# A change to a kernel

A Trainium2 kernel in Tile. Each change is traced through the code before it is run; then its result is given, and at the end why.

## The inputs

The reference program's inputs, by name, type and shape:

~~~text
L0_attn_x: float32 [2, 1024, 128]
L0_attn_Wq: float32 [128, 128]
L0_attn_Wk: float32 [128, 128]
L0_attn_Wv: float32 [128, 128]
L0_attn_Wo: float32 [128, 128]
L0_attn_Wd: float32 [1, 128]
L0_attn_bd: float32 [1]
L0_attn_out_scale: float32 [1]
L0_ffn_routers: float32 [4, 128, 16]
L0_ffn_W1: float32 [16, 128, 512]
L0_ffn_W2: float32 [16, 512, 128]
L1_attn_W_ctrl: float32 [128, 864]
L1_attn_b_ctrl: float32 [864]
L1_attn_W_block: float32 [64, 2, 2]
L1_attn_qconv_w: float32 [128, 4]
L1_attn_kconv_w: float32 [128, 4]
L1_attn_vconv_w: float32 [128, 4]
L1_attn_rms_m_w: float32 [8]
L1_attn_rms_v_w: float32 [128]
L1_attn_W_out: float32 [256, 128]
L1_attn_b_out: float32 [128]
L1_ffn_router_w: float32 [8, 128]
L1_ffn_router_b: float32 [8]
L1_ffn_expert_w: float32 [8, 128, 128]
L1_ffn_expert_b: float32 [8, 128]
~~~

## The kernel

This version passes the check below. Parts that the changes do not touch are left out, as marked.

~~~python
import math
from contextlib import ExitStack
import concourse.bass as bass
import concourse.tile as tile
from concourse import mybir
from concourse.masks import make_identity
from concourse._compat import with_exitstack
F32 = mybir.dt.float32
F16 = mybir.dt.float16
I32 = mybir.dt.int32
AF = mybir.ActivationFunctionType
ALU = mybir.AluOpType
# ... lines 13 to 15 left out
PE = mybir.EngineType.PE
ACT = mybir.EngineType.Activation
DVE = mybir.EngineType.DVE
POOL = mybir.EngineType.Pool
SP = mybir.EngineType.SP
P = 128
NB = 2
T = 1024
NT = NB * T // P
# ... lines 25 to 31 left out
TABLE = {AF.Sqrt: "sqrt_and_others", AF.Sigmoid: "sigmoid_and_others", AF.Silu: "silu_and_others", AF.Sin: "silu_and_others", AF.Tanh: "silu_and_others", AF.Ln: "natural_log_exp_and_others", AF.Exp: "natural_log_exp_and_others"}
class Net:
# ... lines 34 to 41 left out
    def constants(self):
        nc, cp = self.nc, self.const
        self.ident = cp.tile([P, P], F32, name="ident")
        make_identity(nc, self.ident)
# ... lines 46 to 50 left out
        nc.gpsimd.affine_select(out=tri, in_=ones, pattern=[[1, P]], compare_op=ALU.is_gt,
                                fill=0.0, base=0, channel_multiplier=-1)
# ... lines 53 to 65 left out
        nc.gpsimd.affine_select(out=low, in_=ones, pattern=[[-1, P]], compare_op=ALU.is_gt,
                                fill=0.0, base=0, channel_multiplier=1)
# ... lines 68 to 71 left out
    def ps(self, shape, dt=F32, tag="mm", bufs=2, name=None):
        return self.pps.tile(shape, dt, name=name or tag, tag=tag, bufs=bufs)
    def attn0_load(self):
# ... lines 75 to 80 left out
        nc.sync.dma_start(bd, ins["bd"].unsqueeze(0).to_broadcast([P, 1]))
        osc = w["osc"] = pool.tile([P, 1], F32, name="osc")
        nc.sync.dma_start(osc, ins["out_scale"].unsqueeze(0).to_broadcast([P, 1]))
    def attn0_prepare(self):
        nc, pool, w = self.nc, self.apool, self.aw
        p0 = self.ps([P, P], tag="h", bufs=3)
        nc.tensor.transpose(p0, w["Wo"], self.ident)
# ... lines 88 to 94 left out
        ps = self.ps([P, P], tag="h", bufs=3)
# ... lines 96 to 99 left out
    def attn0_decay(self, ld):
        nc, pool, w = self.nc, self.apool, self.aw
        nc.vector.tensor_scalar(ld, ld, w["bd"], None, ALU.add)
        self.act(ld, ld, AF.Exp, scale=-1.0)
        nc.vector.tensor_scalar(ld, ld, 1.0, None, ALU.add)
        nc.vector.reciprocal(ld, ld)
        self.act(ld, ld, AF.Ln, bias=self.eps8)
        dist = pool.tile([P, T], F32, name="dist", tag="dist")
        nc.gpsimd.iota(dist.bitcast(I32), pattern=[[-1, T]], base=T - P - 1, channel_multiplier=1)
        nc.vector.tensor_scalar(dist, dist.bitcast(I32), 0.0, None, ALU.max)
        self.dist, self.ld = dist, ld
    def decay(self, b):
        nc, pool, dist, ld = self.nc, self.apool, self.dist, self.ld
        wts = []
        for i in range(8):
            wt = pool.tile([P, (i + 1) * P], F32, name=f"wt{i}", tag=f"wt{i}", bufs=2)
            self.act(wt, dist[:, (7 - i) * P:], AF.Exp, scale=ld[:, 8 * b + i:8 * b + i + 1])
            nc.gpsimd.tensor_tensor(wt[:, i * P:(i + 1) * P], wt[:, i * P:(i + 1) * P], self.low, ALU.mult)
            wts.append(wt)
        return wts
    def attn0_inputs(self, xnT):
        nc, pool = self.nc, self.apool
        v2 = self.v2 = pool.tile([P, NT, P], F32, name="v2")
        gT = self.gT = pool.tile([P, NB * T], F32, name="gT")
        for h in range(4):
# ... lines 125 to 128 left out
            nc.scalar.copy(v2[:, 4 * h:4 * h + 4, :], ps)
            ps = self.ps([P, 512], tag="h", bufs=3)
            nc.tensor.matmul(ps, self.aT, xnT[:, 512 * h:512 * (h + 1)], start=True, stop=True)
            nc.scalar.copy(gT[:, 512 * h:512 * (h + 1)], ps)
            yield
    def attn0(self, xnT, put, b, tb):
# ... lines 135 to 138 left out
        def scores(i):
            k = min(4, i + 1 - first)
            ps = self.ps([P, k * P], tag="h", bufs=3)
            s0 = b * T + i * P
            t0 = b * T + first * P
            nc.tensor.matmul(ps, self.gT[:, s0:s0 + P], xnT[:, t0:t0 + k * P], start=True, stop=True)
            pt[i] = pool.tile([P, k * P], F32, name="pt", tag="pt", bufs=2)
            nc.vector.tensor_tensor(pt[i], ps, self.wt[b][i][:, first * P:(first + k) * P], ALU.mult)
        scores(first)
        for i in range(first, 8):
# ... lines 149 to 151 left out
            for j in range(min(4, i + 1 - first)):
                nc.tensor.matmul(op[:, j, :], pt[i][:, j * P:(j + 1) * P], self.v2[:, 8 * b + i, :],
                                 start=(i == first and j == 0), stop=(i == 7),
                                 skip_group_check=True)
        put(b, tb, op)
    def load_experts(self):
# ... lines 158 to 166 left out
        def load(q):
            e = slice(2 * q, 2 * q + 2)
# ... lines 169 to 171 left out
    def route(self, st, G, lg, wout, slot, wprev=None):
# ... lines 173 to 175 left out
        def over_e(a):
            return a.unsqueeze(2).to_broadcast([P, G, E])
        def over_g(a):
            return a.unsqueeze(1).to_broadcast([P, G, E])
# ... lines 180 to 200 left out
        self.act(th, d, AF.Tanh, scale=-0.5)
# ... lines 202 to 205 left out
        for i in range(G):
            k = G - i
            nc.tensor.matmul(pre[:, i + 1:, :], self.ones16,
                             oh[:, i:i + 1, :].to_broadcast([P, k, E]),
# ... lines 210 to 226 left out
    def scatter(self, out, slots, rows, G, bound):
        tc, nc = self.tc, self.nc
        key = out.tensor.name
        for j in range(G):
# ... lines 231 to 233 left out
            if key in self.scattered:
                tc.declare_no_dep(i.ins, group=key, reason="other rows")
            tc.add_to_no_dep_group(key, i.ins)
            self.scattered.add(key)
# ... lines 238 to 243 left out
    def ffn0_slots(self):
# ... lines 245 to 248 left out
        self.slots = [self.dram.tile([NS * P, RW], F32, name=f"rows{l}") for l in range(NL)]
        self.result = self.dram.tile([NT * P, P], F32, name="result")
        self.zero = lambda l: (
            nc.sync.dma_start(self.slots[l].rearrange("(n p) r -> p n r", p=P), z.unsqueeze(1).to_broadcast([P, NS, RW]))
            if l < NL else
            nc.sync.dma_start(self.result.rearrange("(n p) r -> p n r", p=P), z[:, 0:P].unsqueeze(1).to_broadcast([P, NT, P])))
    def ffn0(self, xnT, rows0, normalised, between):
# ... lines 256 to 260 left out
        with tc.manual_schedule(engines={PE, ACT, DVE}):
            next(normalised)
            prepare = self.attn0_prepare()
            next(prepare)
            ld = self.apool.tile([P, NT], F32, name="ld")
            for g in range(4):
# ... lines 267 to 270 left out
                slot = self.small.tile([P, 4], I32, name="slot", tag="slot", bufs=3)
                r = rows0[:, 4 * g:4 * g + 4, :]
                route = self.route(st, 4, lg[:, :, 1:], r[:, :, 128], slot)
                next(route)
                nc.vector.tensor_copy(ld[:, 4 * g:4 * g + 4], lg[:, :, 0])
                next(normalised, None)
                next(prepare, None)
                for _ in route:
                    pass
                self.scatter(self.slots[0], slot, r, 4, NS * P)
                next(inputs)
            self.attn0_decay(ld)
            for _ in between(-1):
                pass
# ... lines 285 to 288 left out
    def ffn0_layer(self, l, fill):
# ... lines 290 to 293 left out
        g, xT, yp, hp, act = {}, {}, {}, {}, {}
        def enter(q):
# ... lines 296 to 301 left out
            xp = self.ps([P, 3 * P], tag="mm", name="xT")
            for j in range(3):
                nc.tensor.transpose(xp[:, j * P:(j + 1) * P], g[q][:, j, 0:P], self.ident)
            xT[q] = pool.tile([P, 3 * P], F32, name="xT", tag="xT", bufs=2)
            nc.vector.tensor_copy(xT[q], xp)
        def up(i):
            q, u = divmod(i, 4)
            e, mp = 2 * q + u // 2, u % 2
            c = slice((u // 2) * CAP, (u // 2 + 1) * CAP)
            hp = self.ps([P, 2, CAP], tag="h", bufs=3)
            for m in range(2):
                w = slice((2 * mp + m) * P, (2 * mp + m + 1) * P)
                nc.tensor.matmul(hp[:, m, :], self.w1[:, e, w], xT[q][:, c], start=True, stop=True)
            act[i] = pool.tile([P, 2, CAP], F32, name="a", tag="a", bufs=3)
            self.act(act[i], hp, AF.Silu)
        def down(i):
            q, u = divmod(i, 4)
            e, mp = 2 * q + u // 2, u % 2
            c = slice((u // 2) * CAP, (u // 2 + 1) * CAP)
# ... lines 321 to 325 left out
        def leave(q):
            gate = g[q][:, :, 128]
            yT = pool.tile([P, 3 * P], F32, name="yT", tag="yT", bufs=2)
            nc.scalar.copy(yT, yp[q])
# ... lines 330 to 332 left out
            if not last:
# ... lines 334 to 338 left out
                next(route)
# ... lines 340 to 344 left out
            rp = self.ps([P, 3, P], tag="mm", name="rowsp")
            for j in range(3):
                nc.tensor.transpose(rp[:, j, :], yT[:, j * P:(j + 1) * P], self.ident)
            yield
            yield
            for _ in route:
                pass
            nc.vector.tensor_tensor(rows[:, :, 0:P], rp, gate.unsqueeze(2).to_broadcast([P, 3, P]), ALU.mult)
# ... lines 353 to 359 left out
        for i in range(4 * Q):
# ... lines 361 to 366 left out
            if leaving:
                next(leaving, None)
            if u == 3:
                leaving = leave(q)
                next(leaving)
        for _ in leaving:
            next(fill, None)
        if not last:
            self.fullest(st, l + 1)
        for _ in fill:
            pass
    def act(self, out, in_, func, **kw):
        tc, nc = self.tc, self.nc
        def after(i, j):
            tc.add_manual_dep(i.ins, j.ins.name, mybir.DependencyInfo(mybir.DependencyClass.NoSync, mybir.DependencyReason.DATA),
                              reason="tables")
        key = TABLE[func]
        if key != self.tables[0]:
            load = nc.scalar.preload_act_table_set(key)
            for j in self.tables[2]:
                after(load, j)
            self.tables = (key, load, [])
        i = nc.scalar.activation(out, in_, func, **kw)
        after(i, self.tables[1])
        self.tables[2].append(i)
        return i
    def blocks(self, cp):
# ... lines 394 to 396 left out
        first = nc.gpsimd.affine_select(out=m, in_=ones3, pattern=[[-8, 16], [0, 8]], compare_op=ALU.is_ge,
                                fill=0.0, base=0, channel_multiplier=1)
# ... lines 399 to 401 left out
        nc.gpsimd.affine_select(out=m, in_=m, pattern=[[8, 16], [0, 8]], compare_op=ALU.is_ge,
                                fill=0.0, base=7, channel_multiplier=-1)
        self.block = m.rearrange("p h i -> p (h i)")
        self.nblock = cp.tile([P, P], F32, name="nblock")
        nc.vector.tensor_scalar(self.nblock, self.block, -1.0, None, ALU.mult)
        id3 = self.ident.rearrange("p (h i) -> p i h", h=16)
        u = self.unit = cp.tile([P, 8], F32, name="unit")
# ... lines 409 to 417 left out
        self.eps12 = col("eps12", 1e-12)
        self.eps6 = col("eps6", 1e-6)
# ... lines 420 to 427 left out
    def load_l1(self, pool, tmp):
# ... lines 429 to 438 left out
        for col, k in enumerate(("q", "k", "v")):
            put(col, 0, P, bcol[off[k]:off[k] + P].unsqueeze(1))
        for col, k in ((3, "a"), (4, "be")):
            put(col, 0, P, bcol[off[k]:off[k] + 16].unsqueeze(1).to_broadcast([16, 8]).rearrange("h (i o) -> h i o", o=1))
        for hb in range(2):
            put(5, 64 * hb, 64, bcol[off["ug"] + hb:off["ug"] + P:2].unsqueeze(1))
            put(6, 64 * hb, 64, bcol[off["cand"] + hb:off["cand"] + P:2].unsqueeze(1))
            put(9, 64 * hb, 64, bcol[off["ang"]:off["ang"] + 64].unsqueeze(1))
        g["conv"] = pool.tile([P, 3, 4], F32, name="convw")
        for i, k in enumerate(("qconv_w", "kconv_w", "vconv_w")):
# ... lines 449 to 456 left out
        for hb in range(2):
            s = slice(64 * hb, 64 * hb + 64)
# ... lines 459 to 461 left out
        nc.sync.dma_start(g["rm"], ins["rms_m_w"].unsqueeze(0).to_broadcast([16, 8]).rearrange("h (i o) -> h i o", o=1))
        g["ogb"] = pool.tile([1, P], F32, name="ogb")
        nc.sync.dma_start(g["ogb"], bcol[off["og"]:off["og"] + P].unsqueeze(0))
        g["bout"] = pool.tile([1, P], F32, name="bout")
        nc.sync.dma_start(g["bout"], ins["b_out"].unsqueeze(0))
# ... lines 467 to 469 left out
        nc.sync.dma_start(g["rb"], ins["router_b"].unsqueeze(0))
# ... lines 471 to 474 left out
    def prep_l1(self, pool):
# ... lines 476 to 486 left out
        for h in range(2):
            ps = self.ps([P, 4, P])
            for j in range(4):
                nc.tensor.transpose(ps[:, j, :], g["ew"][:, 4 * h + j, :], self.ident)
            nc.scalar.copy(ewT[:, 4 * h:4 * h + 4, :], ps)
        ps = self.ps([P, 8])
        nc.tensor.transpose(ps, g["rw"], self.ident[0:8, 0:8])
        rwT = g["rwT"] = pool.tile([P, 8], F32, name="rwT")
        nc.scalar.copy(rwT, ps)
        g["wuc"] = pool.tile([P, 2, P], F32, name="wuc")
        for i, key in enumerate(("ug", "cand")):
            nc.vector.tensor_copy(g["wuc"][:, i].rearrange("p (c n) -> p c n", c=2),
                                  W[:, off[key]:off[key] + P].rearrange("p (n c) -> p c n", c=2))
        g["rep"] = pool.tile([P, 2, 16, 8], F32, name="rep")
        for i, key in enumerate(("a", "be")):
            nc.vector.tensor_copy(g["rep"][:, i], W[:, off[key]:off[key] + 16].unsqueeze(2).to_broadcast([P, 16, 8]))
        for i, key in enumerate(("q", "k", "v")):
            if key not in self.PE_CONV:
                continue
            wt = g["taps_" + key] = pool.tile([P, 4, P], F32, name=f"taps_{key}")
            for j in range(4):
                nc.vector.tensor_scalar(wt[:, j, :], self.ident, g["conv"][:, i, j:j + 1], None, ALU.mult)
            ps = self.ps([P, 4, P])
            for j in range(4):
                nc.tensor.matmul(ps[:, j, :], self.ones, wt[:, j, :], start=True, stop=True)
            nc.vector.tensor_tensor(wt, ps, W[:, off[key]:off[key] + P].unsqueeze(1).to_broadcast([P, 4, P]), ALU.mult)
        cb = g["cb"] = pool.tile([P, 3, 4], F32, name="convb")
        cs = pool.tile([P, 3, 4], F32, name="convs")
        w = g["conv"]
        nc.vector.tensor_copy(cs[:, :, 0:1], w[:, :, 0:1])
        for j in range(1, 4):
            nc.vector.tensor_tensor(cs[:, :, j], cs[:, :, j - 1], w[:, :, j], ALU.add)
        nc.vector.tensor_tensor(cb[:, :, 3], cs[:, :, 3], g["b"][:, 0:3], ALU.mult)
        for t in range(3):
# ... lines 521 to 547 stand in the diff
        o = self.off[key]
        ps = self.ps([P, T], tag=f"t{b}", bufs=1)
# ... lines 550 to 555 stand in the diff
            d = 3 - j
            nc.vector.scalar_tensor_tensor(y[:, d:], ps[:, 0:T - d], w[:, i, j:j + 1], y[:, d:], ALU.mult, ALU.add)
        nc.vector.tensor_tensor(y[:, 0:3], y[:, 0:3], g["cb"][:, i, 0:3], ALU.add)
        yield
        self.act(y, y, AF.Silu)
# ... lines 561 to 578 stand in the diff
        H = 512
        r = pool.tile([P, 2, H], F32, name=f"{key}_{b}", tag=f"vec_{key}", bufs=2 if key == "c" else 1)
        for h in range(2):
            ps = self.ps([P, H])
            nc.tensor.matmul(ps, g["wuc"][:, i], xT[:, H * h:H * (h + 1)], start=True, stop=True)
            d = slice(64 * h, 64 * h + 64)
            for c in range(2):
                self.act(r[d, c], ps[64 * c:64 * c + 64, :], func, bias=g["b"][64 * c:64 * c + 64, 5 + i:6 + i])
        return r
    def vec_angles(self, b, xT, pool):
        nc, g = self.nc, self.l1
        H = 512
        ang = pool.tile([P, H], F32, name=f"ang_{b}", tag="vec_ang")
        ps = self.ps([P, H])
        for h in range(2):
            nc.tensor.matmul(ps[64 * h:64 * h + 64, :], g["W"][:, self.off["ang"]:self.off["ang"] + 64],
                             xT[:, H * h:H * (h + 1)], start=True, stop=True)
        nc.scalar.activation(ang, ps, AF.Identity, bias=g["b"][:, 9:10])
        t = pool.tile([P, H], F32, name="ang_n", tag="vec_t", bufs=2)
        magic = 12582912.0
        nc.vector.tensor_scalar(t, ang, 1.0 / (2 * math.pi), magic, ALU.mult, ALU.add)
        nc.vector.tensor_scalar(t, t, magic, None, ALU.subtract)
        yield
        hi = 6.28125
        nc.vector.scalar_tensor_tensor(ang, t, -hi, ang, ALU.mult, ALU.add)
        nc.vector.scalar_tensor_tensor(ang, t, -(2 * math.pi - hi), ang, ALU.mult, ALU.add)
# ... lines 605 to 608 left out
    def vec_sin(self, b, ang, t, pool):
# ... lines 610 to 613 left out
        self.act(ang, t, AF.Sin, scale=-1.0, bias=self.halfpi)
        return sa, ang
    def vec_scan(self, b, r, pool, v):
# ... lines 617 to 623 left out
        for j in range(2):
            a, b_ = wb[:, 2 * j:2 * j + 1], wb[:, 2 * j + 1:2 * j + 2]
            nb = nwb[:, 2 * j + 1:2 * j + 2]
            for i, (x, y, s) in enumerate(((ca, sa, nb), (sa, ca, b_))):
                nc.scalar.activation(m[:, i, j, :], x, AF.Copy, scale=a)
                nc.vector.scalar_tensor_tensor(m[:, i, j, :], y, s, m[:, i, j, :], ALU.mult, ALU.add)
                yield
                tt(m[:, i, j, :], m[:, i, j, :], r["u"][:, i], ALU.mult)
                yield
        for c in range(2):
            t = pool.tile([P, H], F32, name="vec_n", tag="vec_t", bufs=2)
            nc.scalar.activation(t, r["u"][:, c], AF.Copy, scale=-1.0, bias=1.0)
            tt(d[:, c, :], d[:, c, :], t, ALU.mult)
            yield
        def compose(z, m, d, L, C):
            def at(t_):
                return slice(t_, L * C, C)
            nc.vector.tensor_copy(z[:, :, 0:2, at(0)], m[:, :, :, at(0)])
            nc.vector.tensor_copy(z[:, :, 2, at(0)], d[:, :, at(0)])
            for s in range(1, C):
                p = [pool.tile([P, 2, 3, L], F32, name=f"vp{i}", tag=f"vp{i}_{L}", bufs=2) for i in range(2)]
                for i in range(2):
# ... lines 646 to 653 stand in the diff
        yield from compose(z1, m, d, 64, 8)
        e1 = z1[:, :, :, 7::8]
        z2 = pool.tile([P, 2, 3, 64], F32, name="vec_z2", tag="vec_z2")
        yield from compose(z2, e1[:, :, 0:2, :], e1[:, :, 2, :], 8, 8)
        e2 = z2[:, :, :, 7::8]
        z3 = pool.tile([P, 2, 3, 8], F32, name="vec_z3", tag="vec_z3")
        yield from compose(z3, e2[:, :, 0:2, :], e2[:, :, 2, :], 1, 8)
        def apply(out, z, st, tmp):
            tt(out, z[:, :, 0], st[:, 0:1].to_broadcast(out.shape), ALU.mult)
            tt(tmp, z[:, :, 1], st[:, 1:2].to_broadcast(out.shape), ALU.mult)
            tt(out, out, tmp, ALU.add)
            tt(out, out, z[:, :, 2], ALU.add)
        s3 = pool.tile([P, 2, 1], F32, name="vec_s3", tag="vec_s3")
        nc.vector.memset(s3, 0.0)
        nc.vector.tensor_copy(s3[64:P], z3[0:64, :, 2, 7:8])
        s2 = pool.tile([P, 2, 9], F32, name="vec_s2", tag="vec_s2")
        t2 = pool.tile([P, 2, 8], F32, name="vec_t2", tag="vec_t2")
        nc.vector.tensor_copy(s2[:, :, 0:1], s3)
        apply(s2[:, :, 1:9], z3, s3.to_broadcast([P, 2, 8]), t2)
        s1 = pool.tile([P, 2, 65], F32, name="vec_s1", tag="vec_s1")
        t1 = pool.tile([P, 2, 64], F32, name="vec_t1", tag="vec_t1")
        nc.vector.tensor_copy(s1[:, :, 0:1], s3)
        def grp(x, n, s):
            return x.rearrange("p c (n s) -> p c n s", s=s)
        zg = z2.rearrange("p c k (n s) -> p c k n s", s=8)
        for c in range(2):
            for k in range(2):
                o, sb = (s1[:, c, 1:65], t1[:, c])[k], s2[:, k, 0:8]
                tt(o.rearrange("p (n s) -> p n s", s=8), zg[:, c, k], sb.unsqueeze(2).to_broadcast([P, 8, 8]), ALU.mult)
        tt(s1[:, :, 1:65], s1[:, :, 1:65], t1, ALU.add)
        tt(s1[:, :, 1:65], s1[:, :, 1:65], z2[:, :, 2, :], ALU.add)
        yield
        t0 = m[:, 0]
        zg = z1.rearrange("p c k (n s) -> p c k n s", s=8)
        for c in range(2):
            for k in range(2):
                o, sb = (v[:, c], t0[:, c])[k], s1[:, k, 0:64]
                tt(o.rearrange("p (n s) -> p n s", s=8), zg[:, c, k], sb.unsqueeze(2).to_broadcast([P, 64, 8]), ALU.mult)
                yield
# ... lines 693 to 699 stand in the diff
        d = dict(b=b, x=pp[:, 0], z=pp[:, 1], pool=pool, zl=zl)
# ... lines 701 to 723 stand in the diff
    def delta_step(self, d, r, s):
        nc, pool, b = self.nc, d["pool"], d["b"]
        x, z = d["x"], d["z"]
        if s % 4 == 0:
            d["vx"] = d["vn"]
        nc.tensor.matmul(x[:, :, 0:8], self.block, d["vx"][:, s % 4], start=True, stop=False, skip_group_check=True)
        nc.tensor.matmul(x, self.nblock, d["pr"], start=False, stop=True, skip_group_check=True)
        za = pool.tile([P, 32, 16], F32, name="za", tag=f"za{b}", bufs=1)
        nc.gpsimd.tensor_tensor(za, d["zs"], self.delta_over(r["a"], s), ALU.mult)
# ... lines 733 to 739 stand in the diff
        nc.scalar.copy(zs, z)
    def delta_q(self, d, r, s):
        if s % 2 == 0:
            d["rp"] = d["pool"].tile([P, 2, 32, 16], F32, name="rp", tag=f"rp{d['b']}", bufs=2)
        self.nc.gpsimd.tensor_tensor(d["rp"][:, s % 2], d["zs"], self.delta_over(r["q"], s), ALU.mult)
        if s % 2 == 1:
            d["next"] = (s, d["rp"].rearrange("p s n (w j) -> p j s w n", w=2))
    def delta_read(self, d, h):
        nc = self.nc
        if h == 0:
            d["rd"] = d["next"], self.ps([P, 2, 2, 32], tag="r", bufs=2)
        (s, rp), ps = d["rd"]
        for j in range(4 * h, 4 * h + 4):
            nc.tensor.matmul(ps, self.colsel[:, j].rearrange("p h i -> p (h i)"), rp[:, j], start=(j == 0), stop=(j == 7))
        if h == 1:
            rq = d["rq"].rearrange("p w (n s) -> p s w n", s=32)
            for w in range(2):
                nc.scalar.copy(rq[:, s - 1:s + 1, w], ps[:, :, w])
    def delta_chain(self, d, pool):
        nc, b = self.nc, d["b"]
        L = 32
        zs = d["zs"]
        pt = pool.tile([P, L, P], F32, name="pt", tag=f"pT{b}", bufs=1)
        st = d["st"] = pool.tile([P, L, 8], F32, name="st", tag=f"st{b}", bufs=1)
        nc.gpsimd.memset(st[:, 0], 0.0)
        nc.gpsimd.tensor_copy(st[:, 1], zs[:, 0, 0:8])
        for g in range(8):
            n = slice(4 * g, 4 * g + 4)
            px = pool.tile([P, 4, 16, 8], F32, name="px", tag="px", bufs=4)
            (nc.vector if g % 3 < 2 else nc.gpsimd).tensor_tensor(
                px, zs[:, n, 8:16].unsqueeze(2).to_broadcast([P, 4, 16, 8]),
                self.mask8.unsqueeze(1).to_broadcast([P, 4, 16, 8]), ALU.mult)
            ps = self.ps([P, 4, P], tag="mm")
            for j in range(4):
                nc.tensor.transpose(ps[:, j, :], px[:, j].rearrange("p h i -> p (h i)"), self.ident)
            nc.scalar.copy(pt[:, n], ps)
            yield
        for n in range(1, L - 1):
            ps = self.ps([P, 8], tag="r", bufs=2)
            nc.tensor.matmul(ps, pt[:, n], st[:, n], start=True, stop=True)
            nc.vector.tensor_tensor(st[:, n + 1], ps, zs[:, n, 0:8], ALU.add)
            yield
    def delta_correct(self, d, pool):
        nc, b = self.nc, d["b"]
        L = 32
        se = pool.tile([P, L, 16, 8], F32, name="se", tag=f"pT{b}", bufs=1)
        pp = self.ps([P, T], tag=f"t{b}", bufs=1, name=f"cor{b}")
        rd = d["rq"][:, 0]
        for g in range(8):
            n = slice(4 * g, 4 * g + 4)
            (nc.vector if g % 3 < 2 else nc.gpsimd).tensor_tensor(
                se[:, n], d["st"][:, n].unsqueeze(2).to_broadcast([P, 4, 16, 8]),
                self.mask8.unsqueeze(1).to_broadcast([P, 4, 16, 8]), ALU.mult)
        for g in range(8):
            for j in range(4 * g, 4 * g + 4):
                c = slice(32 * j, 32 * j + 32)
                nc.tensor.matmul(pp[:, c], se[:, j].rearrange("p h i -> p (h i)"), d["rq"][:, 1, c], start=True, stop=True)
            if g % 4 == 3:
                c = slice(512 * (g // 4), 512 * (g // 4) + 512)
                nc.vector.tensor_tensor(rd[:, c], rd[:, c], pp[:, c], ALU.add)
            yield
    def out_gate(self, b, xT, gate):
        nc, g = self.nc, self.l1
        for q in range(2):
            og = self.ps([P, 4, P])
            for j in range(4):
                n = 4 * q + j
                nc.tensor.matmul(og[:, j, :], xT[:, n * P:(n + 1) * P], g["W"][:, self.off["og"]:self.off["og"] + P],
                                 start=(j == 0), stop=False, skip_group_check=True)
            nc.tensor.matmul(og, self.ones[0:1, :], g["ogb"].unsqueeze(1).to_broadcast([1, 4, P]), start=False, stop=True,
                             skip_group_check=True)
            self.act(gate[:, 4 * q:4 * q + 4], og, AF.Sigmoid)
            yield
    def ffn1(self, b, xT, x1, pool):
# ... lines 814 to 816 left out
        for n in range(N):
            nc.tensor.matmul(lg[:, n, :], xT[:, n * P:(n + 1) * P], g["rwT"], start=(n == 0), stop=False, skip_group_check=True)
        nc.tensor.matmul(lg, self.ones[0:1, :], g["rb"].unsqueeze(1).to_broadcast([1, N, 8]), start=False, stop=True,
                         skip_group_check=True)
# ... lines 821 to 825 left out
        nc.vector.tensor_tensor(d, lg, mx.unsqueeze(2).to_broadcast([P, N, 8]), ALU.subtract)
        nc.vector.scalar_tensor_tensor(sel, d, 0.0, self.rev16[:, 8:16].unsqueeze(1).to_broadcast([P, N, 8]),
                                       ALU.is_ge, ALU.mult)
        nc.vector.tensor_reduce(mx, sel, AX.X, ALU.max)
        nc.vector.tensor_tensor(sel, sel, mx.unsqueeze(2).to_broadcast([P, N, 8]), ALU.is_equal)
        self.act(d, d, AF.Exp)
        nc.vector.tensor_reduce(w, d, AX.X, ALU.add)
        self.act(w, w, AF.Ln)
        self.act(w, w, AF.Exp, scale=-1.0)
        nc.vector.tensor_tensor(sel, sel, w.unsqueeze(2).to_broadcast([P, N, 8]), ALU.mult)
        selT = pool.tile([8, N, P], F32, name=f"selT_{b}", tag="selT_")
        for q in range(2):
            ps = self.ps([8, 4, P])
            for j in range(4):
                nc.tensor.transpose(ps[:, j, :], sel[:, 4 * q + j, :], self.ident)
            nc.scalar.copy(selT[:, 4 * q:4 * q + 4], ps)
            yield
        ewT = g["ewT"].rearrange("p e o -> p (e o)")
        for n in range(N):
            xt = xT[:, n * P:(n + 1) * P]
            o = x1[:, 8 * b + n, :]
            eb = self.ps([P, P])
            nc.tensor.matmul(eb, selT[:, n, :], g["eb"], start=True, stop=True)
            nc.vector.tensor_tensor(o, o, eb, ALU.add)
            for h in range(2):
                y = self.ps([P, 4, P], tag=f"t{n % 2}", bufs=1)
                nc.tensor.matmul(y, xt, ewT[:, 512 * h:512 * (h + 1)], start=True, stop=True)
                for j in range(4):
                    nc.vector.scalar_tensor_tensor(o, y[:, j, :], sel[:, n, 4 * h + j:4 * h + j + 1], o,
                                                   ALU.mult, ALU.add)
                yield
    def vec_norm(self, b, vec, pool):
        nc = self.nc
        sq = pool.tile([P, 2, 512], F32, name="vec_sq", tag="vec_m")
        nc.scalar.activation(sq, vec, AF.Square)
        ps = self.ps([P, 512])
        for c in range(2):
            nc.tensor.matmul(ps, self.hblock, sq[:, c], start=(c == 0), stop=(c == 1))
        rs = pool.tile([P, 512], F32, name="vec_rs", tag="vec_t", bufs=2)
        self.act(rs, ps, AF.Ln, bias=self.eps6, scale=1.0 / P)
        self.act(rs, rs, AF.Exp, scale=-0.5)
# ... lines 867 to 873 stand in the diff
                n = 4 * q + j
                h, i = n // 4, n % 4
                for c in range(2):
                    nc.tensor.matmul(po[:, j], vec[:, c, i * P:(i + 1) * P], g["wo2h"][:, h, c, :],
                                     start=(j == 0 and c == 0), stop=False, skip_group_check=True)
            nc.tensor.matmul(po, self.ones[0:1, :], g["bout"].unsqueeze(1).to_broadcast([1, 4, P]), start=False, stop=False,
                             skip_group_check=True)
            for j in range(4):
                n = 4 * q + j
                nc.tensor.matmul(po[:, j], reads[:, n * P:(n + 1) * P], g["wo1"], start=False, stop=True,
                                 skip_group_check=True)
            s = slice(4 * q, 4 * q + 4)
            o = pool.tile([P, 4, P], F32, name="o1", tag="o1", bufs=2)
            nc.vector.tensor_tensor(o, po, gate[:, s], ALU.mult)
            nc.vector.tensor_tensor(o, o, x1[:, 8 * b + 4 * q:8 * b + 4 * q + 4, :], ALU.add)
            put(b, q, o)
    def layer1(self, x1, pool):
        tc, nc = self.tc, self.nc
        out = self.out.rearrange("b (n p) d -> p b n d", p=P)
        def put(b, q, o):
            (nc.sync, nc.scalar)[q].dma_start(out[:, b, 4 * q:4 * q + 4, :], o)
        xT = [pool.tile([P, T], F32, name=f"x1T_{b}") for b in range(NB)]
        r, d, v, gate = [{}, {}], {}, {}, {}
        rq = [pool.tile([P, 2, T], F32, name=f"rq{b}") for b in range(NB)]
        zl = [pool.tile([P, 32, 16], F32, name=f"zl{b}") for b in range(NB)]
        B = range(NB)
        with tc.tile_pool(name="vec", bufs=1) as vp:
# ... lines 901 to 920 stand in the diff
                            self.delta_read(d[b], h)
            with tc.tile_pool(name="scan", bufs=1) as dp, tc.manual_schedule(engines={PE, ACT, DVE, POOL}):
                self.tail1(d, xT, x1, v, gate, fill, put, vp, pool, dp)
    PE_CONV = ("v",)
    class Fill:
        def __init__(self, *gens):
            self.gens = list(gens)
        def add(self, gen):
            self.gens.append(gen)
        def pull(self, n=1):
            while n and self.gens:
                try:
                    next(self.gens[0])
                    n -= 1
                except StopIteration:
                    self.gens.pop(0)
        def drain(self):
            while self.gens:
                self.pull(1)
    def prep1(self, x1, xT, r, rq, vp, dp):
        nc = self.nc
        B = range(NB)
        c4 = vp.tile([P, 2, 3, 512], F32, name="c4", tag="vec_z1").rearrange("p a b c -> p (a b c)")[:, 0:NT * P]
# ... lines 944 to 947 left out
        anchor = dp.tile([P, 1], F32, name="anchor")
        self.tables = ("", None, [nc.scalar.copy(anchor, self.eps5)])
        st = vp.tile([P, NT, 6], F32, name="ln2_st")
        mv = vp.tile([P, NT, 2], F32, name="ln2_mv")
        rs = vp.tile([P, NT], F32, name="ln2_rs")
        def stats(g):
            s = slice(4 * g, 4 * g + 4)
            nc.vector.tensor_tensor(x1[:, s], x1[:, s], c4[:, s], ALU.add)
            for n in range(4 * g, 4 * g + 4):
                nc.vector.bn_stats(st[:, n, :], x1[:, n, :])
            for n in range(4 * g, 4 * g + 4):
                nc.vector.bn_aggr(mv[:, n, :], st[:, n, :])
        def factors(b):
            s = slice(8 * b, 8 * b + 8)
            self.act(rs[:, s], mv[:, s, 1], AF.Ln, bias=self.eps5)
            self.act(rs[:, s], rs[:, s], AF.Exp, scale=-0.5)
        def apply(b, g):
            ps = self.ps([P, 4 * P])
            xs = vp.tile([P, 4, P], F32, name="xn2", tag=("vec_t", "vec_ang")[g], bufs=2 - g)
            for j in range(4):
                n = 8 * b + 4 * g + j
                nc.vector.tensor_scalar(xs[:, j], x1[:, n, :], mv[:, n, 0:1], rs[:, n:n + 1], ALU.subtract, ALU.mult)
                nc.tensor.transpose(ps[:, j * P:(j + 1) * P], xs[:, j], self.ident)
            nc.scalar.copy(xT[b][:, 512 * g:512 * (g + 1)], ps)
        for b in B:
            r[b]["v"] = rq[b][:, 1]
            for key in ("k", "q", "a", "kb"):
# ... lines 975 to 1016 stand in the diff
        corr = [self.delta_correct(d[b], dp) for b in B]
        late = self.Fill()
        for b in B:
            late.add(self.ffn1(b, xT[b], x1, pool))
        for g in range(8):
            for b in B:
                next(scan[b])
                fill.pull(1)
        for s in range(31):
            for b in B:
                next(scan[b], None)
                if s % 1 == 0:
                    late.pull(1)
                fill.pull(1)
        fill.drain()
        late.drain()
        for b in B:
            self.vec_norm(b, v[b], vp)
        for b in B:
            for _ in corr[b]:
# ... lines 1037 to 1042 stand in the diff
            yield
            gate[b] = pool.tile([P, 8, P], F32, name=f"gate{b}")
            yield from self.out_gate(b, xT[b], gate[b])
            ang, t = yield from self.vec_angles(b, xT[b], vp)
            v[b] = self.vec_part(b, 1, xT[b], vp)
            yield
            sa, ca = self.vec_sin(b, ang, t, vp)
            yield
            yield from self.vec_scan(b, dict(u=u, c=v[b], sa=sa, ca=ca), vp, v[b])
    def ffn0_dense(self, rows):
        tc, nc, sm = self.tc, self.nc, self.small
        out = self.result
        tt = nc.vector.tensor_tensor
        with tc.tile_pool(name="dense", bufs=1) as pool:
            with tc.For_i(0, NT * P, P) as row:
                x = pool.tile([P, P], F32, name="dx", tag="dx")
                nc.sync.dma_start(x, rows[bass.ds(row, P), :])
                for l in range(NL):
                    ps = self.ps([P, P])
                    nc.tensor.transpose(ps, x, self.ident)
                    xT = pool.tile([P, P], F32, name="dxT", tag="dxT")
                    nc.vector.tensor_copy(xT, ps)
# ... lines 1065 to 1074 left out
                    nc.scalar.activation(d, d, AF.Exp)
# ... lines 1076 to 1080 left out
                    for e in range(E):
# ... lines 1082 to 1085 left out
                        nc.scalar.activation(a, hp, AF.Silu)
# ... lines 1087 to 1092 left out
    def normalised(self, x, rows, xT):
# ... lines 1094 to 1104 left out
        def root(g):
            s = slice(4 * g, 4 * g + 4)
            self.act(rs[:, s], mv[:, s, 1], AF.Sqrt, bias=self.eps5)
        def factors(g):
            s = slice(4 * g, 4 * g + 4)
            nc.vector.reciprocal(rs[:, s], rs[:, s])
            nc.vector.scalar_tensor_tensor(nm[:, s], mv[:, s, 0], -1.0, rs[:, s], ALU.mult, ALU.mult)
        def apply(g):
            for n in range(4 * g, 4 * g + 4):
                nc.scalar.activation(rows[:, n, 0:P], x[:, n, :], AF.Identity, bias=nm[:, n:n + 1], scale=rs[:, n:n + 1])
        def transpose(g):
            ps = self.ps([P, 4 * P])
            for j in range(4):
                nc.tensor.transpose(ps[:, j * P:(j + 1) * P], rows[:, 4 * g + j, 0:P], self.ident)
            nc.scalar.copy(xT[:, 512 * g:512 * (g + 1)], ps)
# ... lines 1120 to 1140 left out
    def run(self):
        tc, nc, ins = self.tc, self.nc, self.ins
        ctx = self.ctx
        main = ctx.enter_context(tc.tile_pool(name="main", bufs=1))
        x1 = main.tile([P, NT, P], F32, name="x1")
        xin = ins["x"].rearrange("b (n p) d -> p (b n) d", p=P)
        for g in range(4):
            nc.sync.dma_start(x1[:, 4 * g:4 * g + 4], xin[:, 4 * g:4 * g + 4])
        self.constants()
        late = ctx.enter_context(tc.tile_pool(name="late", bufs=1))
        with tc.tile_pool(name="ps0", bufs=1, space=PSUM) as self.pps, tc.tile_pool(name="w", bufs=1) as self.wpool, tc.tile_pool(name="f", bufs=1) as self.fpool:
            xnT = self.wpool.tile([P, NB * T], F32, name="xnT")
            with tc.tile_pool(name="a", bufs=1) as self.apool, tc.manual_schedule(engines={SP}):
# ... lines 1154 to 1163 left out
                def put(b, tb, op):
                    s = slice(8 * b + 4 * tb, 8 * b + 4 * tb + 4)
                    nc.vector.tensor_tensor(x1[:, s, :], x1[:, s, :], op, ALU.add)
                def between(l):
                    if l <= 0:
                        self.wt = getattr(self, "wt", []) + [self.decay(l + 1)]
# ... lines 1170 to 1178 left out
                self.ffn0(xnT, rows0, self.normalised(x1, rows0, xnT), between)
# ... lines 1180 to 1183 left out
            full = nc.values_load(fi, min_val=0, max_val=NB * T,
# ... lines 1185 to 1187 left out
        self.pps = ctx.enter_context(tc.tile_pool(name="ps1", bufs=1, space=PSUM))
        with tc.tile_pool(name="l1", bufs=1) as pool:
            self.layer1(x1, pool)
# ... lines 1191 to 1199 left out
def kernel(**inputs):
# ... lines 1201 to 1209 left out
    out = nc.dram_tensor("out_x", (NB, T, P), F32, kind="ExternalOutput").ap()
# ... lines 1211 to 1214 left out
~~~

## The check

Each version is built for the chip and then run in the instruction-level simulator with its race detector on. The run must end, and the outputs must be finite and agree with the reference within bounds. A version can fail by a data race, a semaphore race, a deadlock, NaN or inf, wrong values, a read of memory that it has not written, or a refusal by the build. The simulator fills memory that was never written with NaN and refuses most reads of bytes that still belong to an earlier tile. Tile gives a tile its slot at its first write; tiles of one tag take their slots in the order in which the code first writes them, while other ready work may be reordered; a deadlock over slots is found when the kernel is built.

## Change 1, to the kernel above

~~~diff
--- before.py
+++ after.py
@@ -521,27 +521,36 @@
             nc.vector.scalar_tensor_tensor(cb[:, :, t], cs[:, :, 2 - t], -1.0, g["b"][:, 0:3], ALU.mult, ALU.mult)
     def heads_norm(self, x, eps, scale, tp, tags=("sq", "ln"), pool=False):
         nc = self.nc
+        sq = tp.tile([P, 2, 512], F32, name="sq", tag=tags[0], bufs=self.BUFS.get(tags[0][:-1], 1))
+        ln = tp.tile([P, 2, 512], F32, name="ln", tag=tags[1], bufs=self.BUFS.get(tags[1][:-1], 1))
+        ps = [None, None]
         for h in range(2):
             s = slice(512 * h, 512 * (h + 1))
-            sq = tp.tile([P, 512], F32, name="sq", tag=tags[0], bufs=2)
             if pool:
-                nc.gpsimd.tensor_tensor(sq, x[:, s], x[:, s], ALU.mult)
+                nc.gpsimd.tensor_tensor(sq[:, h], x[:, s], x[:, s], ALU.mult)
             else:
-                nc.scalar.activation(sq, x[:, s], AF.Square)
-            ps = self.ps([P, 512])
-            nc.tensor.matmul(ps, self.block, sq, start=True, stop=True)
-            ln = tp.tile([P, 512], F32, name="ln", tag=tags[1], bufs=2)
-            self.act(ln, ps, AF.Ln, bias=eps, scale=scale)
-            self.act(ln, ln, AF.Exp, scale=-0.5)
-            (nc.gpsimd if pool else nc.vector).tensor_tensor(x[:, s], x[:, s], ln, ALU.mult)
-    def delta_gates(self, b, xT, r):
+                nc.scalar.activation(sq[:, h], x[:, s], AF.Square)
+        yield
+        for h in range(2):
+            ps[h] = self.ps([P, 512])
+            nc.tensor.matmul(ps[h], self.block, sq[:, h], start=True, stop=True)
+        for h in range(2):
+            self.act(ln[:, h], ps[h], AF.Ln, bias=eps, scale=scale)
+        for h in range(2):
+            self.act(ln[:, h], ln[:, h], AF.Exp, scale=-0.5)
+        yield
+        for h in range(2):
+            s = slice(512 * h, 512 * (h + 1))
+            (nc.gpsimd if pool else nc.vector).tensor_tensor(x[:, s], x[:, s], ln[:, h], ALU.mult)
+    def delta_gate(self, b, i, xT, r):
         nc, g = self.nc, self.l1
-        for i, name in enumerate(("a", "kb")):
-            for h in range(2):
-                s = slice(512 * h, 512 * (h + 1))
-                ps = self.ps([P, 512], tag="r")
-                nc.tensor.matmul(ps, g["rep"][:, i].rearrange("p h i -> p (h i)"), xT[:, s], start=True, stop=True)
-                self.act(r[name][:, s], ps, AF.Sigmoid, bias=g["b"][:, 3 + i:4 + i])
+        y = r[("a", "kb")[i]]
+        for h in range(2):
+            s = slice(512 * h, 512 * (h + 1))
+            ps = self.ps([P, 512], tag="r", bufs=2)
+            nc.tensor.matmul(ps, g["rep"][:, i].rearrange("p h i -> p (h i)"), xT[:, s], start=True, stop=True)
+            self.act(y[:, s], ps, AF.Sigmoid, bias=g["b"][:, 3 + i:4 + i])
+            yield
     def delta_conv(self, b, i, key, xT, y, pool):
         nc, g = self.nc, self.l1
         W, w = g["W"], g["conv"]
@@ -550,6 +559,7 @@
         for h in range(2):
             s = slice(512 * h, 512 * (h + 1))
             nc.tensor.matmul(ps[:, s], W[:, o:o + P], xT[:, s], start=True, stop=True)
+        yield
         nc.scalar.activation(y, ps, AF.Identity, scale=w[:, i, 3:4], bias=g["cb"][:, i, 3:4])
         yield
         for j in range(3):
@@ -561,18 +571,18 @@
     def delta_conv_pe(self, b, i, key, xT, y):
         nc, g = self.nc, self.l1
         wt = g["taps_" + key]
-        ps = self.ps([P, T], tag=f"t{b}", bufs=1)
         for h in range(2):
-            lo, hi = 512 * h, 512 * (h + 1)
+            lo = 512 * h
+            ps = self.ps([P, 512])
             for j in (3, 2, 1, 0):
                 d = 3 - j
                 s = max(lo, d)
-                nc.tensor.matmul(ps[:, s:hi], wt[:, j, :], xT[:, s - d:hi - d], start=(j == 3), stop=(j == 0),
+                nc.tensor.matmul(ps[:, s - lo:], wt[:, j, :], xT[:, s - d:lo + 512 - d], start=(j == 3), stop=(j == 0),
                                  skip_group_check=True)
-        nc.tensor.matmul(ps[:, 0:3], self.ident, g["cb"][:, i, 0:3], start=False, stop=True, skip_group_check=True)
-        yield
-        self.act(y, ps, AF.Silu, bias=g["cb"][:, i, 3:4])
-        yield
+            if h == 0:
+                nc.tensor.matmul(ps[:, 0:3], self.ident, g["cb"][:, i, 0:3], start=False, stop=True, skip_group_check=True)
+            self.act(y[:, lo:lo + 512], ps, AF.Silu, bias=g["cb"][:, i, 3:4])
+            yield
     def vec_part(self, b, i, xT, pool):
         nc, g = self.nc, self.l1
         key, func = (("u", AF.Sigmoid), ("c", AF.Silu))[i]
@@ -646,8 +656,7 @@
                     tt(p[i], z[:, i:i + 1, :, at(s - 1)].to_broadcast([P, 2, 3, L]),
                        m[:, :, i:i + 1, at(s)].to_broadcast([P, 2, 3, L]), ALU.mult)
                 tt(p[0][:, :, 2, :], p[0][:, :, 2, :], d[:, :, at(s)], ALU.add)
-                if L == 64:
-                    yield
+                yield
                 tt(z[:, :, :, at(s)], p[0], p[1], ALU.add)
                 yield
         z1 = pool.tile([P, 2, 3, H], F32, name="vec_z1", tag="vec_z1")
@@ -693,7 +702,7 @@
         tt(v, v, t0, ALU.add)
         yield
         tt(v, v, z1[:, :, 2, :], ALU.add)
-    def delta_start(self, b, pool, r, rq, zl):
+    def delta_start(self, b, pool, rq, zl):
         nc = self.nc
         L = 32
         pp = self.ps([P, 2, L, 16], tag=f"t{b}", bufs=1, name=f"xz{b}")
@@ -701,23 +710,24 @@
         zs = pool.tile([P, L, 16], F32, name="zs", tag=f"zs{b}", bufs=2)
         nc.gpsimd.memset(zs[:, :, 0:8], 0.0)
         nc.gpsimd.tensor_copy(zs[:, :, 8:16], self.unit.unsqueeze(1).to_broadcast([P, L, 8]))
-        nc.vector.tensor_copy(d["z"], zs)
+        nc.scalar.copy(d["z"], zs)
         d["zs"] = zs
         d["rq"] = rq
-        self.delta_v(d, r, 0)
-        self.delta_product(d, r, 0)
         return d
     def delta_over(self, a, s):
         return a.rearrange("p (n s) -> p n s", s=32)[:, :, s:s + 1].to_broadcast([P, 32, 16])
-    def delta_v(self, d, r, s):
-        vx = d["vn"] = d["pool"].tile([P, 4, 32, 8], F32, name="vx", tag=f"vx{d['b']}", bufs=2)
+    def delta_v(self, d, r, s, part=0):
+        nc = self.nc
+        if part == 0:
+            d["vn"] = d["pool"].tile([P, 4, 32, 8], F32, name="vx", tag=f"vx{d['b']}", bufs=2)
+        vx = d["vn"]
         v = r["v"].rearrange("p (n s) -> p s n", s=32)[:, s:s + 4, :]
         if s == 0:
-            self.nc.gpsimd.tensor_tensor(vx, v.unsqueeze(3).to_broadcast([P, 4, 32, 8]),
-                                         self.unit.unsqueeze(1).unsqueeze(1).to_broadcast([P, 4, 32, 8]), ALU.mult)
+            nc.gpsimd.tensor_tensor(vx, v.unsqueeze(3).to_broadcast([P, 4, 32, 8]),
+                                    self.unit.unsqueeze(1).unsqueeze(1).to_broadcast([P, 4, 32, 8]), ALU.mult)
             return
-        for j in range(8):
-            self.nc.scalar.activation(vx[:, :, :, j], v, AF.Copy, scale=self.unit[:, j:j + 1])
+        for j in range(2 * part, 2 * part + 2):
+            nc.scalar.activation(vx[:, :, :, j], v, AF.Copy, scale=self.unit[:, j:j + 1])
     def delta_product(self, d, r, s):
         d["pr"] = d["pool"].tile([P, 32, 16], F32, name="pr", tag=f"pr{d['b']}", bufs=1)
         self.nc.vector.tensor_tensor(d["pr"], d["z"], self.delta_over(r["k"], s), ALU.mult)
@@ -733,7 +743,9 @@
         if s >= 1:
             self.delta_q(d, r, s - 1)
         nc.vector.tensor_tensor(x, x, self.delta_over(r["kb"], s), ALU.mult)
+        yield
         nc.vector.tensor_tensor(z, x, za, ALU.add)
+        yield
         if s < 31:
             self.delta_product(d, r, s + 1)
         zs = d["zs"] = d["zl"] if s == 31 else pool.tile([P, 32, 16], F32, name="zs", tag=f"zs{b}", bufs=2)
@@ -867,7 +879,8 @@
         nc.vector.tensor_tensor(vec, vec, rs.unsqueeze(1).to_broadcast([P, 2, 512]), ALU.mult)
     def late_out(self, b, reads, vec, gate, x1, put, pool):
         nc, g = self.nc, self.l1
-        self.heads_norm(reads, self.eps6, 1.0 / 8, pool)
+        for _ in self.heads_norm(reads, self.eps6, 1.0 / 8, pool):
+            pass
         for q in range(2):
             po = self.ps([P, 4, P])
             for j in range(4):
@@ -901,20 +914,22 @@
             fill = self.Fill(self.fillers(xT, vp, pool, v, gate))
             with tc.tile_pool(name="delta", bufs=1) as dp:
                 with tc.manual_schedule(engines={PE, ACT, DVE, POOL}):
-                    self.prep1(x1, xT, r, rq, vp, dp)
+                    for step in self.prep1(x1, xT, r, rq, vp, dp):
+                        if step == "v":
+                            for b in B:
+                                d[b] = self.delta_start(b, dp, rq[b], zl[b])
+                                self.delta_v(d[b], r[b], 0)
                     for b in B:
-                        d[b] = self.delta_start(b, dp, r[b], rq[b], zl[b])
-                    for b in B:
-                        self.heads_norm(r[b]["q"], self.eps12, 1.0, dp, ("rp0", "rp1"), pool=True)
+                        self.delta_product(d[b], r[b], 0)
                     for s in range(32):
                         for b in B:
-                            self.delta_step(d[b], r[b], s)
+                            for _ in self.delta_step(d[b], r[b], s):
+                                if s >= 2:
+                                    fill.pull(1)
                             if s >= 3:
                                 self.delta_read(d[b], (s + 1) % 2)
-                            if s % 4 == 2 and s < 30:
-                                self.delta_v(d[b], r[b], s + 2)
-                            if s >= 2:
-                                fill.pull(1)
+                            if s < 28:
+                                self.delta_v(d[b], r[b], s // 4 * 4 + 4, s % 4)
                     for b in B:
                         self.delta_q(d[b], r[b], 31)
                         for h in (1, 0, 1):
@@ -975,42 +990,50 @@
                 r[b][key] = dp.tile([P, T], F32, name=f"{key}_{b}")
         def conv(b, key):
             i = "qkv".index(key)
-            if key in self.PE_CONV:
+            if key == "v" and b == 0:
                 yield from self.delta_conv_pe(b, i, key, xT[b], r[b][key])
             else:
                 yield from self.delta_conv(b, i, key, xT[b], r[b][key], dp)
         c = {(b, key): conv(b, key) for b in B for key in "kqv"}
+        gates = {(b, i): self.delta_gate(b, i, xT[b], r[b]) for b in B for i in range(2)}
+        def steps(*names):
+            for b, key in names:
+                next(c[b, key] if key in "kqv" else gates[b, int(key)], None)
         stats(0)
         stats(1)
         factors(0)
         stats(2)
         apply(0, 0)
         apply(0, 1)
-        next(c[0, "k"])
         stats(3)
         factors(1)
-        self.delta_gates(0, xT[0], r[0])
+        steps((0, "k"), (0, "k"))
+        steps((0, "0"), (0, "0"))
         apply(1, 0)
         apply(1, 1)
-        next(c[1, "k"])
-        next(c[0, "k"])
-        next(c[0, "v"])
-        self.delta_gates(1, xT[1], r[1])
-        next(c[1, "k"])
+        steps((0, "1"), (0, "1"))
+        steps((1, "k"), (0, "k"), (1, "k"))
+        steps((0, "q"), (0, "q"), (1, "k"))
+        steps((1, "0"), (1, "0"), (0, "q"))
+        steps((1, "1"), (1, "1"))
+        steps((1, "v"), (1, "v"), (1, "v"))
+        norms = [self.heads_norm(r[b]["k"], self.eps12, 1.0, dp, (f"rp{b}", f"rp{b}")) for b in B]
+        steps((0, "k"), (1, "k"))
         for b in B:
-            next(c[b, "k"], None)
-        next(c[0, "v"])
-        next(c[1, "v"])
-        next(c[0, "q"])
-        next(c[0, "q"])
-        next(c[1, "v"])
-        next(c[1, "q"])
-        next(c[1, "q"])
-        next(c[0, "q"], None)
-        next(c[1, "q"], None)
+            next(norms[b])
+        steps((0, "q"), (0, "v"))
+        steps((1, "q"), (1, "q"), (1, "v"))
+        steps((0, "v"), (1, "q"), (1, "q"))
+        yield "v"
         for b in B:
-            self.heads_norm(r[b]["k"], self.eps12, 1.0, dp, ("zs0", "zs1"))
+            next(norms[b])
+        for b in B:
+            next(norms[b], None)
             nc.vector.tensor_tensor(r[b]["kb"], r[b]["k"], r[b]["kb"], ALU.mult)
+        norms = [self.heads_norm(r[b]["q"], self.eps12, 1.0, dp, (f"rp{b}", f"rp{b}"), pool=True) for b in B]
+        for _ in range(3):
+            for b in B:
+                next(norms[b], None)
     def tail1(self, d, xT, x1, v, gate, fill, put, vp, pool, dp):
         B = range(NB)
         scan = [self.delta_chain(d[b], dp) for b in B]
@@ -1037,6 +1060,7 @@
                 pass
         for b in B:
             self.late_out(b, d[b]["rq"][:, 0], v[b], gate[b], x1, put, dp)
+    BUFS = {'zs': 2, 'rp': 2}
     def fillers(self, xT, vp, pool, v, gate):
         for b in range(NB):
             u = self.vec_part(b, 0, xT[b], vp)
~~~

### Trace

1. Hunks in order.
 - `heads_norm` becomes a generator. Its `sq` and `ln` grow to `[P, 2, 512]`, the buffer count comes from `self.BUFS`, and it uses two "mm" banks.
 - `delta_gates` becomes the generator `delta_gate`, on tag "r".
 - `delta_conv` gains a yield after its matmuls (tag `t{b}`).
 - `delta_conv_pe` moves from `t{b}` to "mm", one bank per half.
 - `compose` always yields.
 - `delta_start` copies z on ScalarE and drops `delta_v` and `delta_product`.
 - `delta_v` is split into four parts.
 - `delta_step` becomes a generator with two yields.
 - `late_out` exhausts `heads_norm`.
 - `layer1` drives `prep1` as a generator.
 - `prep1` is reordered, and batch 1's v uses `delta_conv`.
 - `BUFS` is added.

2. Does every converted function still get run? `prep1` is iterated by `for step in self.prep1(...)`, and `delta_step` by `for _ in self.delta_step(...)`. `late_out` loops to the end. The gates are advanced through `steps`, where `key in "kqv"` is false for "0" and "1", so `gates[b, int(key)]` is taken. `delta_start(b, dp, rq[b], zl[b])` matches the new signature. No call is left that merely makes a generator.

3. Does each conv reach its end? `delta_conv` needs four advances: matmuls, Identity, the three taps with the head fix, Silu.
 - (0,k): two in `steps((0, "k"), (0, "k"))`, the third in `(1,k),(0,k),(1,k)`, the fourth in `steps((0, "k"), (1, "k"))`.
 - (1,k): two, then one beside (0,q), then the fourth.
 - (0,q): two, one beside the gates, and one in `steps((0, "q"), (0, "v"))`.
 - (1,v): three together, the fourth in `(1,q),(1,q),(1,v)`.
 - (1,q): two there and two in `steps((0, "v"), (1, "q"), (1, "q"))`.
 - (0,v): this is the PE form with two yields, one per half. It is advanced twice, and each advance includes that half's Silu.
 
 Each gate has two halves and gets two advances. All end before `yield "v"`.

4. Is any input read before it is made? `steps((0, "k"), ...)` follows `apply(0, 0)` and `apply(0, 1)`, which fill both halves of `xT[0]`. The (1,·) steps follow `apply(1, 0)` and `apply(1, 1)`. `factors(1)` follows `stats(2)` and `stats(3)`. The first advance of the k norms squares k after the fourth k advances, so after Silu. That closes.

5. PSUM tag `t{b}`, one buffer of 4 KiB. On t0, k's tile is last read in its third advance, before (0,q) first writes its own. Then q's taps finish before `xz0`. On t1, k's third advance precedes the first of the three (1,v) advances. The v taps are in that same group and (1,q) starts later; its taps precede `xz1`. No later tile has to precede its predecessor's last reader on the ordered engines, so no slot cycle forms.

6. Tag "mm", two buffers. `heads_norm` now holds `ps[0]` and `ps[1]` together. Could another generator's "mm" tile fall between the second matmul and the Ln reads? The yield stands before the matmuls and after both Exps, so the two banks are written and read within one advance. `delta_conv_pe` also writes and reads its bank before its yield. `[P, 512]` fp32 is 2048 bytes, one bank. "r" still has two buffers in `delta_gate`, the default of `ps`.

7. PE conv indices. At h=0, j=3: `ps[:, 0:]` from `xT[:, 0:512]`. At j=0: d=3, s=3, `ps[:, 3:]` has 509 columns, `xT[:, 0:509]` has 509. At h=1, j=0: s=512, `ps[:, 0:]` has 512, `xT[:, 509:1021]` has 512. The j=3 matmul covers the whole bank with `start`, so later ones add. The head fix on `ps[:, 0:3]` comes with h=0, in the bank that holds columns 0 to 2, before its Silu. Correct.

8. Batch 1's v on VectorE: are its constants there? `cb[:, :, t]` and `cb[:, :, 3]` span all three convs, `g["conv"]` is `[P, 3, 4]`, and `W[:, o:o + P]` with `off["v"]` is what `prep_l1` multiplies into the taps. The PE taps are conv weight times W, the same sum. The destination `rq[1][:, 1]` is a `[P, T]` row.

9. Tags "rp0" and "rp1". `tags[0][:-1]` gives "rp", so 2 buffers, matching `delta_q`'s `bufs=2`. `[P, 2, 512]` and `[P, 2, 32, 16]` are both 4096 bytes, so no growth. For b=0 the order of first writes is k's sq, k's ln, q's sq, q's ln, then the first `rp` at s=1. k's sq is last read in advance two and k's ln in advance three, both before q's generator starts. In `late_out`, "s" and "l" are not in `BUFS`: one buffer of 4096 bytes replaces two of 2048.

10. Are the norms complete? The k norms get one advance before "v" and two after; the third does the multiply, and then `kb` is formed from the normalised k. The q norms get three. `delta_product(..., 0)` comes after `prep1` is exhausted, so it reads normalised k.

11. `delta_start` at "v": GpSimd writes `zs` in columns 0:8 and 8:16, all 16. `nc.scalar.copy(d["z"], zs)` writes fp32 to PSUM, which the Trainium skill's PSUM page allows ScalarE for 4-byte dtypes. z is 512 fp32, one bank. `delta_v` then reads v, complete by step 3.

12. `delta_v` parts. At s=0 the call has base 4, part 0, a new tile and j=0,1. At s=1, 2, 3 it fills j=2 to 7. At s=4 `d["vx"] = d["vn"]` takes the full tile, and only afterwards does part 0 replace `vn`. At s=27 base is 28, part 3; s=28 uses it and no more are made. Base 0 is passed only by the initial call, so the `s == 0` early return is not hit in the loop. With two buffers, the tile for base 8 (s=4) takes the slot last read at s=3.

13. v shares `rq[:, 1]` with the reads. At even s from 4, `delta_read` with h=1 writes steps s-4 and s-3, in both w. Could it overwrite v not yet expanded? At s=4 it writes steps 0 and 1, while `delta_v` reads 8 to 11. At s=6 it writes 2 and 3. The expansion is always ahead.

14. `delta_step` yields. The fills come between `x * kb` and `z = x + za`, and again before the product. `d["vx"]`, `d["pr"]` and `za` are held across them. The printed fillers use "mm" and "vec" tags, not `t{b}`, `r`, `za` or `pr`. `out_gate`, `vec_part` and `vec_angles` read each "mm" tile before yielding.

15. `compose` yields more often: p tiles have tag `vp{i}_{L}`, two buffers, and only one `vec_scan` runs at a time in `Fill`. Left-over pulls are taken by `fill.drain()` before `vec_norm`. Some of `vec_scan` and `ffn1` is left out, and nothing printed there depends on the count of yields.

16. Weighing: no step leaves a fault. The riskiest new access is `delta_v`'s read of v at `yield "v"`. It is closed by the second (0,v) advance in `steps((0, "v"), (1, "q"), (1, "q"))` and the fourth (1,v) advance in `steps((1, "q"), (1, "q"), (1, "v"))`. The forecast is that the version passes, with the remaining doubt in the lines left out.

Verdict before the run: it passes the check (chance of passing: 87 in 100).

### Result

The version passed the check.

## Why change 1 passed

A near version deadlocked:

~~~text
DeadlockException: Deadlock detected!
Tile mm_4902 (needed by I-4903, InstMatmult from kernel.py::534) is waiting for a slot of tag 'mm' (without tag= or offset=, a tile's tag is its name) of pool 'ps1' (bufs=2); all of that tag's slots are held by mm_4894, mm_4897.
If the tiles on a line above must be live at the same time, raise bufs= for their tag or give some of them another tag.
  line 1234, in kernel: with tile.TileContext(nc, schedule_with_timeline_sim=True) as tc:
~~~

From that version to this one:

~~~diff
--- before.py
+++ after.py
@@ -531,7 +531,8 @@
             else:
                 nc.scalar.activation(sq[:, h], x[:, s], AF.Square)
+        yield
+        for h in range(2):
             ps[h] = self.ps([P, 512])
             nc.tensor.matmul(ps[h], self.block, sq[:, h], start=True, stop=True)
-        yield
         for h in range(2):
             self.act(ln[:, h], ps[h], AF.Ln, bias=eps, scale=scale)
~~~

The place most easily broken is `heads_norm`, now a generator that holds two "mm" tiles, `ps[0]` and `ps[1]`, while "mm" has `bufs=2`. In this version the `yield` stands before `ps[h] = self.ps([P, 512])`, and both Ln reads and both Exps follow with no yield between. The second advance therefore writes the two banks and issues their readers before any other code can ask for an "mm" slot.

The near version put that `yield` after the matmuls. `for b in B: next(norms[b])` then ran batch 0's two matmuls, left both slots held with their Ln reads still unissued in the suspended generator, and went on to batch 1, whose matmul needs a third slot. PE, ACT and DVE are under `manual_schedule`. On ACT the Ln reads come after the Silu of (0,v), and that Silu needs matmuls which on PE come after the waiting one, so the slots are never freed. The message shows this shape: `mm_4902`, needed by an `InstMatmult`, waits while `mm_4894` and `mm_4897` hold both slots. It does not name their owners; batch 0's `ps[0]` and `ps[1]` are the likely ones. The rule comes from the message and the code: tiles live together must not exceed the tag's `bufs`.

On a chip. No chip run of this version is shown, and a pass in the simulator leaves that open.

The trace in hindsight. The forecast was right. Step 6 decided it: "The yield stands before the matmuls and after both Exps", which is exactly what the near version lacked.

Step 15's "only one `vec_scan` runs at a time in `Fill`" holds: `fillers` runs its batches one after the other in one generator. 

Steps 14 and 15 rested partly on left-out lines of `vec_angles`, `vec_sin`, `vec_scan` and `ffn1`; step 8 relied on left-out lines for where `off` and the weights are loaded. The pass settles for the checker the doubts over slots, the split `delta_v` and the early read at `yield "v"`.

To carry over. When a function becomes a generator that is advanced in turn with others, count the PSUM tiles written but not yet read for the last time at each `yield`, over all the generators, against the tag's `bufs`.
